# A change to a kernel

A Trainium2 kernel in raw Bass. Each change is traced through the code before it is run; then its result is given, and at the end why.

## The kernel

This version passes the check below. Parts that the changes do not touch are left out, as marked.

~~~python
import math
from contextlib import ExitStack
import concourse.bass as bass
from concourse import mybir
F32 = mybir.dt.float32
F16 = mybir.dt.float16
I32 = mybir.dt.int32
U32 = mybir.dt.uint32
ALU = mybir.AluOpType
ACT = mybir.ActivationFunctionType
X_AXIS = mybir.AxisListType.X
P = 128
# ... lines 13 to 15 left out
def build(nc, x, ctxT, mask, WqT, bq, Wk, bk, Wv, bv, w_routerT, gate_up, down, w_gateT, w_upT, w_downT,
          fm_wT, fm_b, fc_wT, fc_b, centroidsT, expert_biases, Ws_up, Ws_down, W_up, W_down, out):
    TOK, D = x.shape
    NB, _, S2 = ctxT.shape
    NT = TOK // P
    TPB = NT // NB
    KC = D // P
    SL = S2 - P
    QS = float(D) ** -0.5
    E0, _, F2 = gate_up.shape
    F0 = F2 // 2
    FC0 = F0 // P
    E1, _, F1 = W_up.shape
    TOP1 = 8
    HD = fm_b.shape[0]
    NH = D // HD
    FD = 2 * HD
    HG = P // FD
    NG = NH // HG
    NX0 = 32
    NX1 = 192
    assert NX0 >= E0 - 1 + TOK // P and NX1 >= E1 - 1 + TOK * TOP1 // P
    RING = 8
    GROUPS0, GROUPS1 = NX0 // RING, NX1 // RING
    scaled0 = nc.dram_tensor("scaled0", [TOK, D], F32).ap()
    routed0 = nc.dram_tensor("routed0", [NX0 * P, D], F32).ap()
    XW = D + 2 * E1
    PAY = 4
    SUMS = 8
    QROWS = P + TOK
    FAR = float(1 << 15)
# ... lines 47 to 52 stand in the diff
    with ctx:
        def sb(name, shape, dt=F32):
            return ctx.enter_context(nc.sbuf_tensor(name, shape, dt))
        sems = {}
        STEPS = {}
        for shared, names in (
            ("attention0_psum", ("xn1T_ps", "s0_ps", "p0T_ps", "attn0_ps")),
            ("ffn0_psum", ("lg0_ps", "gate0_ps", "rank0_ps", "up0_ps", "ffn0_ps")),
            ("attention0_sbuf", ("xn1T", "p0", "p0T")),
            ("ffn0_sbuf", ("sg0", "th0")),
            ("softmax0_steps", ("s0", "nm0", "rinv0")),
            ("norm2_steps", ("x1", "stats2", "mv2", "var2", "xn2")),
            ("router0_steps", ("lg0", "best0", "best_i0", "top0", "sel0", "sgd0", "score0", "xs0")),
            ("hidden0_steps", ("ha0", "h0")),
            ("counts0_steps", ("rank0", "sel_sum0")),
            ("projection1_psum", ("invT_ps", "fc_ps", "xn4T_ps", "lg1_ps", "ffn1_ps", "rank1_ps")),
            ("query1_psum", ("xn3T_ps", "qf_ps")),
            ("norm3_steps", ("x2", "stats3", "mv3", "var3", "xn3", "x2b")),
            ("norm4_steps", ("x3", "stats4", "mv4", "var4", "xn4")),
            ("router1_steps", ("hs1", "biased", "best1", "rep1", "sel1", "sig_d1", "place1", "sig1")),
            ("weights1_steps", ("w_exp1", "w_sig", "w_sel", "w_sum")),
            ("shares1_steps", ("w_sume", "w_inv")),
            ("keys1_steps", ("key1", "sel_sum1", "slots1", "slot1")),
# ... lines 76 to 78 left out
            ("gates1_steps", ("idx_y", "w_col")),
# ... lines 80 to 83 left out
                STEPS[name] = (shared, i + 1, len(names))
        LATER = {}
        for k in range(RING):
            LATER[f"x1_in{k}"] = (f"rows_out{k}", 16 * GROUPS0)
        for i in range(4):
            LATER[f"sums_in{i}"] = (f"w0_in{i}", 32 * NX0 // 4)
        for i, (name, loads) in enumerate((("ctx_in", NB + 6), ("mask_in", 1), ("ffn0_in", 4), ("small1_in", 6))):
            LATER[f"sums_in{4 + i}"] = (name, 16 * loads)
        for k in range(RING):
            LATER[f"placed{k}"] = (f"rows_in{k}", 16 * GROUPS0)
        for name, before in (("x1T_ps", "x0T_ps"), ("x1T", "x0T"), ("up1_ps", "eg0_ps"), ("w_now", "sg0x"), ("h1T", "e0T"),
                             ("dn1_ps", "dn0"), ("y1_1", "y0")):
            LATER[name] = (before, NX0)
        def S(name):
            name = STEPS[name][0] if name in STEPS else name
            name = LATER[name][0] if name in LATER else name
            if name not in sems:
                sems[name] = ctx.enter_context(nc.semaphore(name))
            return sems[name]
        def nth(name, n):
            if name in LATER:
                return n + LATER[name][1]
            if name not in STEPS:
# ... lines 107 to 112 stand in the diff
        ident = sb("ident", [P, P])
        tri = sb("tri", [P, P], F16)
        triinc = sb("triinc", [P, P], F16)
        ones16 = sb("ones16", [P, P], F16)
        ones_row = sb("ones_row", [1, P])
        iota16 = sb("iota16", [P, NX1], F16)
        step128 = sb("step128", [P, NT])
        token_id = sb("token_id", [P, NT])
        neg_half = sb("neg_half", [P, NT])
        stats = sb("stats", [P, 6])
        mv_all = sb("mv_all", [P, NT, 2])
        rstd_all = sb("rstd_all", [P, NT])
        mv = sb("mv", [P, 2])
        var_eps = sb("var_eps", [P, 1])
        rstd = sb("rstd", [P, 1])
        stats4 = sb("stats4", [P, 6])
        mv4 = sb("mv4", [P, 2])
        var4 = sb("var4", [P, 1])
        rstd4 = sb("rstd4", [P, 1])
        small = sb("small", [P, 64])
        yg_odd = sb("yg_odd", [P, D])
        rank = sb("rank", [P, NT, E0])
        sel = sb("sel", [P, NT, E1], F16)
# ... lines 136 to 139 left out
        ended = sb("ended", [P, NX1], F16)
# ... lines 141 to 147 left out
        expert_of = sb("expert_of", [1, NX1], I32)
# ... lines 149 to 153 left out
        pos1 = sb("pos1", [1, NX1])
# ... lines 155 to 157 left out
        row_of = sb("row_of", [1, NX1], I32)
        w_col = sb("w_col", [P, AHEAD])
        idx_y = sb("idx_y", [P, AHEAD], I32)
# ... lines 161 to 179 left out
        R = sb("R", [P, E1 * KC * P + E1 * D])
# ... lines 181 to 216 left out
        g0, y0 = r(RING, D), r(RING, D)
        x0T, sg0, e0T = r(2, KC, P), r(2, F0), r(2, FC0, P)
        key0 = r(NT, E0)
        head_at = r(HG, SL)
        one_lo0 = r(4 * P // 2).bitcast(F16).rearrange("p (k n) -> p k n", k=4)
        one_hi0 = r(4 * NX0 // 2).bitcast(F16).rearrange("p (k n) -> p k n", k=4)
        NUP = E1 * KC * F1
        w_up1 = R[:, 0:NUP].rearrange("p (e c f) -> p e c f", e=E1, c=KC)
        w_dn1 = R[:, NUP:NUP + E1 * D].rearrange("p (e d) -> p e d", e=E1)
        LATE = 24
        r = carver(R, NUP + (E1 - LATE) * D)
        prob = r(2, S2 * HG)
        probT, leftT = r(2, HG, P), r(2, P)
        ofT, oT, inv_wide = r(NG, P), r(NG, P), r(NH, FD)
        th1, hs1T = r(P), r(P)
        yg_even, xn3, xn3T, qf = r(D), r(D), r(KC, P), r(2, NG, P)
        q = carver(Q)
        kbd, vb, vl = q(NB, NH, S2), q(NB, NH, FD), q(NB, NH, FD)
        fcw, wsu, wsd, cen = q(NG, D), q(KC, F1), q(D), q(KC, E1)
        fcb, ebb = q(D), q(E1)
        fm2, fmr, fmc, fmk = q(2, P), q(P), q(1), q(1)
        xn4T = q(KC, P)
# ... lines 239 to 245 stand in the diff
        def bank(b):
            return PS[:, b, :]
        x_t = x.rearrange("(t p) d -> p t d", p=P)
        out_t = out.rearrange("(t p) d -> t p d", p=P)
        block = ctx.enter_context(nc.Block())
        def chunks(a):
            return a.rearrange("(c p) n -> p c n", p=P)
        def tile_loop(eng, body):
            body(0)
            with eng.Fori(1, NT - 1, 1) as t:
                body(t)
            body(NT - 1)
        def group_loop(eng, groups, body):
            body(0)
            with eng.Fori(1, groups - 1, 1) as n:
                body(n)
            body(groups - 1)
        def xn4(t):
            return pay[:, t % PAY, 0:D]
        def yg(u):
            return yg_odd[:, :] if u % 2 else yg_even
        def row(ap, t):
            return ap[:, bass.ts(t, 1), :].rearrange("p a d -> p (a d)")
        @block.sync
        def _(sp):
# ... lines 271 to 298 left out
            def load0(n, k):
# ... lines 300 to 302 left out
                e = sp.value_load(expert_of[0:1, bass.ts(j, 1)], min_val=0, max_val=E0 - 1)
                gu, dn = expert_w[k % WB]
                sp.dma_start(gu, gate_up[bass.ts(e, 1), :, :].rearrange("a (c p) f -> p (a c) f", p=P)).then_inc(S(f"w0_in{k % WB}"), 16)
                sp.dma_start(dn, down[bass.ts(e, 1), :, :].rearrange("a (c p) f -> p (a c) f", p=P)).then_inc(S(f"w0_in{k % WB}"), 16)
            def out0(n, k):
                sp.wait_ge(S("y0"), n * RING + k + 1)
                sp.dma_start(routed0[bass.ts(n * RING + k, P), :], y0[:, k]).then_inc(S(f"rows_out{k}"), 16)
# ... lines 310 to 318 left out
                out0(GROUPS0 - 1, k)
            sp.wait_ge(S("y0"), NX0)
            for k in range(RING):
                sp.wait_ge(S(f"rows_out{k}"), 16 * GROUPS0)
            sp.wait_ge(S("setup1_done"), 1)
            EB = 8
            for i in range(2):
                sp.wait_ge(S(f"yg{i}"), 16)
            for e in range(0, E1, EB):
                for c in range(KC):
                    sp.dma_start(w_up1[:, e:e + EB, c], W_up[e:e + EB, c * P:(c + 1) * P].rearrange("e p f -> p e f")).then_inc(S("w1_in"), 16)
            for e in range(0, E1, EB):
                if e == E1 - LATE:
                    sp.wait_ge(S("attention1_done"), 1)
                sp.dma_start(w_dn1[:, e:e + EB], W_down[e:e + EB].rearrange("e f d -> f e d")).then_inc(S("w1_in"), 16)
            for i in range(PAY):
                sp.wait_ge(S(f"queued{i}"), 16 * TOP1 * (NT // PAY))
            sp.wait_ge(S("pads_in"), 16 * NT)
            sp.wait_ge(S("row_of1"), nth("row_of1", 1))
            for j in range(NX1):
                if j % RING == 0:
                    _, at = nc.values_load_multi_w_load_instructions(row_of[0:1, j:j + RING], engines=(sp.engine,), min_val=0, max_val=E1 * QROWS - P,
# ... lines 341 to 347 stand in the diff
                sp.wait_ge(S(f"placed{k}"), nth(f"placed{k}", 16 * (NX1 // RING)))
            for t in range(NT):
                if t >= SUMS:
                    sp.wait_ge(S("final"), t - SUMS + 1)
                sp.dma_start(sums1[:, t % SUMS], routed1[DUMPS + t * P * TOP1:DUMPS + (t + 1) * P * TOP1, :].rearrange("(p k) d -> p k d", k=TOP1)).then_inc(S(f"sums_in{t % SUMS}"), 16)
            sp.wait_ge(S("out_stored"), 16 * NT)
        def route_counts(pe, E, NX, L):
            pe.wait_ge(S("sel_total"), L + 1)
            pe.matmul(bank(0)[0:E, 0:1], sel_sum[:, 0:E], ones16[:, 0:1], start=True, stop=True).then_inc(S("count_ps"), 1)
            pe.wait_ge(S("tiles"), 2 * (L + 1))
            pe.matmul(bank(1)[:, 0:E], tiles16[0:E, 1:1 + P], tri[0:E, 0:E], start=True, stop=True).then_inc(S("base_ps"), 1)
            pe.matmul(bank(2)[0:E, 0:1], triinc[0:E, 0:E], tiles16[0:E, 0:1], start=True, stop=True).then_inc(S("end_ps"), 1)
            pe.wait_ge(S("ended"), L + 1)
            pe.matmul(bank(3)[0:1, 0:NX], ones16[0:E, 0:1], ended[0:E, 0:NX], start=True, stop=True).then_inc(S("row_ps"), 1)
        def scalar_makes(k, L):
            return L == 1 and k % 2 == 1
        def route_vector(dve, key, one_lo, one_hi, E, NX, per, L):
            n = NT * per
            dve.wait_ge(S("count_ps"), nth("count_ps", L + 1))
            dve.tensor_copy(tiles_of[0:E, 0:1], bank(0)[0:E, 0:1]).then_inc(S("count"), 1)
            dve.wait_ge(S("count"), nth("count", L + 1))
            dve.tensor_scalar(small[0:E, 0:NT], step128[0:E, :], tiles_of[0:E, 0:1], 0.0, ALU.is_lt, ALU.add,
# ... lines 370 to 372 left out
            dve.tensor_scalar(tiles16[0:E, 1:1 + P], ones16[0:E, :], tiles_of[0:E, 1:2], None, ALU.mult).then_inc(S("tiles"), 1)
            dve.wait_ge(S("base_ps"), nth("base_ps", L + 1))
            dve.tensor_scalar(base[:, 0:E], bank(1)[:, 0:E], float(P), 1.0, ALU.mult, ALU.add).then_inc(S("base"), 1)
# ... lines 376 to 382 left out
            dve.tensor_tensor(key, key, sel[:, :, 0:E], ALU.mult).then_inc(S("key"), 1)
# ... lines 384 to 398 left out
            dve.tensor_scalar(slot_lo[:, 0:n], slot_hi[:, 0:n], -float(P), -1.0, ALU.mult, ALU.add).then_inc(S("lo_"), 1)
# ... lines 400 to 402 left out
            def pair4(i, t=None):
                for k in range(4):
# ... lines 405 to 407 left out
                    if not scalar_makes(k, L):
                        dve.tensor_scalar(one_lo[:, k, :], iota16[:, 0:P], slot_lo[:, bass.ts(m, 1)], None, ALU.is_equal).then_inc(S("one_lo"), 1)
                    tok = token_id[:, bass.ts(m if t is None else t, 1)]
                    dve.tensor_scalar(one_hi[:, k, 0:NX], iota16[:, 0:NX], slot_hi[:, bass.ts(m, 1)], tok, ALU.is_equal, ALU.mult).then_inc(S("one_hi"), 1)
# ... lines 412 to 426 left out
        def _(pe):
# ... lines 428 to 452 left out
            def xn1_T(u):
# ... lines 454 to 456 left out
                for c in range(KC):
                    i = pe.transpose(bank(0)[:, c * P:(c + 1) * P], xn1[:, c * P:(c + 1) * P], ident[:, :])
# ... lines 459 to 466 left out
            def probs0_T(u):
# ... lines 468 to 470 left out
                for c in range(2):
                    i = pe.transpose(bank(2)[:, c * P:(c + 1) * P], p0[:, c, :], ident[:, :])
# ... lines 473 to 480 left out
            def xn2_T(u):
# ... lines 482 to 484 left out
                for c in range(KC):
                    i = pe.transpose(bank(4)[:, c * P:(c + 1) * P], xn2[:, c * P:(c + 1) * P], ident[:, :])
# ... lines 487 to 586 left out
            def x0_T(n, k):
# ... lines 588 to 592 left out
                for c in range(KC):
                    i = pe.transpose(bank(4 + p)[:, c * P:(c + 1) * P], g0[:, k, c * P:(c + 1) * P], ident[:, :])
# ... lines 595 to 646 left out
            def xn3_T(u):
# ... lines 648 to 652 left out
                for c in range(KC):
                    i = pe.transpose(bank(5)[:, c * P:(c + 1) * P], xn3[:, c * P:(c + 1) * P], ident[:, :])
# ... lines 655 to 672 left out
            def probs1_T(t, g):
# ... lines 674 to 678 left out
                for h in range(HG):
                    i = pe.transpose(bank(4)[:, h * P:(h + 1) * P], prob[:, p].rearrange("p (k h) -> p h k", h=HG)[:, h, 0:P], ident[:, :])
# ... lines 681 to 687 left out
                pe.transpose(bank(5)[0:SL * HG, 0:P], prob[:, p, P * HG:S2 * HG], ident[:, :]).then_inc(S("leftT_ps"), 1)
# ... lines 689 to 702 left out
            def inv_T(t):
# ... lines 704 to 707 left out
                for g in range(NG):
                    i = pe.transpose(bank(7)[:, g * P:(g + 1) * P], inv_wide[:, HG * g:HG * (g + 1), :].rearrange("p h v -> p (h v)"), ident[:, :])
# ... lines 710 to 715 left out
            def xn4_T(t):
                pe.wait_ge(S("xn4"), nth("xn4", t + 1))
                for c in range(KC):
                    i = pe.transpose(bank(7)[:, c * P:(c + 1) * P], xn4(t)[:, c * P:(c + 1) * P], ident[:, :])
# ... lines 720 to 770 left out
            pe.wait_ge(S("vb"), NB)
            pe.wait_ge(S("vl"), NB)
            xn3_T(1)
            scores1(0, 0)
            scores1(0, 1)
            pe.wait_ge(S("consts1"), 1)
            for t in range(NT):
                attention1(t)
            t = NT - 1
            shared1(t - 1)
            ranks1(t - 1)
            inv_T(t)
            project(t)
            xn4_T(t)
            logits1(t)
            shared1(t)
            ranks1(t)
            pe.wait_ge(S("sel_total"), 2)
            pe.matmul(bank(0)[0:E1, 0:1], sel_sum[:, 0:E1], ones16[:, 0:1], start=True, stop=True).then_inc(S("count1_ps"), 1)
            pe.wait_ge(S("tiles1"), nth("tiles1", 1))
            pe.matmul(bank(1)[0:E1, 0:1], triinc[0:E1, 0:E1], tiles16[0:E1, 0:1], start=True, stop=True).then_inc(S("end1_ps"), 1)
            pe.wait_ge(S("active1"), nth("active1", 1))
# ... lines 793 to 836 stand in the diff
                n = NT // 4
                if i == 1:
                    act.wait_ge(S("x_in"), 16)
                    act.wait_ge(S("ctx_in"), 16 * (NB + 6))
                act.dma_start(X[:, n * i:n * i + n, :], x_t[:, n * i:n * i + n, :]).then_inc(S("x_in"), 16)
            for b in range(NB):
                for m in range(KC):
                    act.wait_ge(S("qk_ps"), KC * b + m + 1)
                    act.activation(qk[:, b, m, :], bank(4 + 2 * b + m)[:, 0:S2], ACT.Copy, scale=QS).then_inc(S("qk"), 1)
            for b in range(NB):
                act.wait_ge(S("bqk_ps"), b + 1)
                act.activation(bqk[0:1, b, :], bank(b)[0:1, 0:S2], ACT.Copy, scale=QS).then_inc(S("bqk"), 1)
            def xn1_T(u):
                act.wait_ge(S("xn1T_ps"), nth("xn1T_ps", u + 1))
                if some(u):
                    act.wait_ge(S("s0_ps"), nth("s0_ps", u))
                act.activation(xn1T.rearrange("p c n -> p (c n)"), bank(0)[:, 0:D], ACT.Copy).then_inc(S("xn1T"), 1)
            def probs0(u):
                act.wait_ge(S("nm0"), nth("nm0", u + 1))
                if some(u):
                    act.wait_ge(S("p0T_ps"), nth("p0T_ps", u))
                if some(u):
                    act.wait_ge(S("rinv0"), nth("rinv0", u))
                act.activation(p0.rearrange("p c n -> p (c n)")[:, 0:S2], s0, ACT.Exp, bias=nm0[:, :], accum_out=rsum[:, :]).then_inc(S("p0"), 1)
            def probs0_T(u):
# ... lines 862 to 864 left out
                act.activation(p0T.rearrange("p c n -> p (c n)"), bank(2)[:, 0:2 * P], ACT.Copy).then_inc(S("p0T"), 1)
            def xn2_T(u):
# ... lines 867 to 869 left out
                act.activation(xn2T.rearrange("p c n -> p (c n)"), bank(4)[:, 0:D], ACT.Copy).then_inc(S("xn2T"), 1)
            def score0(t):
# ... lines 872 to 874 left out
                act.activation(sg_e[:, 0:1], best[:, 0:1], ACT.Exp, scale=-1.0).then_inc(S("sg0"), 1)
            def gate0(t):
# ... lines 877 to 879 left out
                act.activation(th0, bank(5), ACT.Tanh, scale=0.5).then_inc(S("th0"), 1)
# ... lines 881 to 902 left out
            act.activation(fmc, bank(5)[:, 0:1], ACT.Copy).then_inc(S("fmc"), 1)
# ... lines 904 to 924 left out
            def x0_T(n, k):
# ... lines 926 to 929 left out
                act.activation(x0T[:, k % 2].rearrange("p c n -> p (c n)"), bank(4 + k % 2)[:, 0:D], ACT.Copy).then_inc(S("x0T"), 1)
            def silu0(n, k):
# ... lines 932 to 935 left out
                act.activation(sg0[:, k % 2], bank(k % 2), ACT.Silu).then_inc(S("sg0x"), 1)
# ... lines 937 to 945 left out
            def xn3_T(u):
# ... lines 947 to 949 left out
                act.activation(xn3T.rearrange("p c n -> p (c n)"), bank(5)[:, 0:D], ACT.Copy).then_inc(S("xn3T"), 1)
# ... lines 951 to 963 left out
            def probs1_T(t, g):
# ... lines 965 to 967 left out
                act.activation(leftT[0:SL * HG, g % 2], bank(5)[0:SL * HG, 0:P], ACT.Copy).then_inc(S("leftT"), 1)
            def xn4_T(t):
                act.wait_ge(S("xn4T_ps"), nth("xn4T_ps", t + 1))
                act.activation(xn4T.rearrange("p c n -> p (c n)"), bank(7)[:, 0:D], ACT.Copy).then_inc(S("xn4T"), 1)
            def oT_out(t):
# ... lines 973 to 975 left out
                act.activation(oT.rearrange("p g n -> p (g n)"), bank(6), ACT.Copy).then_inc(S("oT"), 1)
            def logits1(t):
# ... lines 978 to 980 left out
                act.activation(th1, bank(7)[:, E1:E1 + P], ACT.Tanh, scale=0.5).then_inc(S("th1"), 1)
                act.activation(row(weight, t), bank(7)[:, 0:E1], ACT.Exp, scale=-1.0).then_inc(S("aff"), 1)
# ... lines 983 to 991 left out
                probs1_T(t, 1)
                probs1(t, 3)
                probs1_T(t, 2)
                if t + 1 < NT:
                    probs1(t + 1, 0)
                probs1_T(t, 3)
                if t >= 1:
                    xn4_T(t - 1)
                    logits1(t - 1)
                if t + 1 < NT:
                    probs1(t + 1, 1)
            for b in range(1, NB):
                key_exps(b)
                value_exps(b)
            xn3_T(0)
            features(0)
            for b in range(1, NB):
                left_exps(b)
            probs1(0, 0)
            probs1(0, 1)
            for t in range(NT):
                attention1(t)
# ... lines 1014 to 1043 stand in the diff
        @block.vector
        def _(dve):
            dve.memset(ones16[:, :], 1.0).then_inc(S("dve_const"), 1)
            dve.memset(ones_row[:, :], 1.0).then_inc(S("dve_const"), 1)
            dve.memset(neg_half[:, :], -0.5).then_inc(S("neg_half"), 1)
            dve.memset(fm2, 0.0).then_inc(S("zeroed"), 1)
            dve.memset(pads[:, :], 0.0).then_inc(S("pads_made"), 1)
            dve.memset(p0, 0.0).then_inc(S("dve_const"), 1)
            dve.memset(v0[:, :, 1, :], 0.0).then_inc(S("dve_const"), 1)
            dve.memset(sel_sum[:, :], 0.0).then_inc(S("dve_const"), 1)
            def stats1(i):
                dve.wait_ge(S("x_in"), 16 if i == 0 else 64)
                part = range(NT // 4 * i, NT // 4 * (i + 1))
                for t in part:
                    dve.bn_stats(weight[:, t, 0:6], X[:, t, :]).then_inc(S("stats1"), 1)
                for t in part:
                    dve.wait_ge(S("stats1"), t + 1)
                    dve.bn_aggr(mv_all[:, t, :], weight[:, t, 0:6]).then_inc(S("mv1"), 1)
                dve.wait_ge(S("mv1"), part[-1] + 1)
                dve.tensor_scalar(rstd_all[:, part[0]:part[-1] + 1], mv_all[:, part[0]:part[-1] + 1, 1], LN_EPS, None, ALU.add).then_inc(S("var1"), 1)
            dve.wait_ge(S("dve_const"), 5)
            dve.wait_ge(S("ctx_in"), 16 * (NB + 6))
            for b in range(NB):
# ... lines 1067 to 1071 left out
            def norm1(u):
                if some(u):
                    dve.wait_ge(S("xn1T_ps"), nth("xn1T_ps", u))
                dve.tensor_scalar(xn1, row(X, u), row(mv_all, u)[:, 0:1], rstd_all[:, bass.ts(u, 1)], ALU.subtract, ALU.mult).then_inc(S("xn1"), 1)
            def softmax0(u, m):
# ... lines 1077 to 1079 left out
                dve.scalar_tensor_tensor(s0, row(msk, m), MASKED, bank(1)[:, 0:S2], ALU.mult, ALU.add).then_inc(S("s0"), 1)
                dve.wait_ge(S("s0"), nth("s0", u + 1))
                dve.tensor_reduce(nm0[:, :], s0, X_AXIS, ALU.max, negate=True).then_inc(S("nm0"), 1)
            def residual1(u):
# ... lines 1084 to 1087 left out
                dve.scalar_tensor_tensor(row(X, u), bank(3)[:, 0:D], rinv[:, :], row(X, u), ALU.mult, ALU.add).then_inc(S("x1"), 1)
# ... lines 1089 to 1098 left out
            def norm_apply(t, name, dst):
                dve.wait_ge(S("rstd" + name), t + 1)
                dve.tensor_scalar(dst, row(X, t), mv[:, 0:1], rstd[:, :], ALU.subtract, ALU.mult).then_inc(S("xn" + name), 1)
# ... lines 1102 to 1105 left out
            def router0(t):
# ... lines 1107 to 1129 left out
                dve.tensor_scalar(xs0, xn2, sg_d[:, 1:2], None, ALU.mult).then_inc(S("xs0"), 1)
# ... lines 1131 to 1134 left out
            def gated0(t):
                dve.wait_ge(S("th0"), nth("th0", t + 1))
                dve.scalar_tensor_tensor(a0, th0, 1.0, bank(5), ALU.add, ALU.mult).then_inc(S("ha0"), 1)
            def hidden0(t):
# ... lines 1139 to 1142 left out
                dve.scalar_tensor_tensor(h0.rearrange("p c n -> p (c n)"), a0, 0.5, bank(6), ALU.mult, ALU.mult).then_inc(S("h0"), 1)
# ... lines 1144 to 1190 left out
            for a in range(2):
                i = dve.tensor_scalar(fmv[:, a, :, 1, :], fmv[:, a, :, 0, :], -1.0, None, ALU.mult)
            fmrv = fmr[0:1, :].rearrange("p (h s e) -> p h s e", s=2, e=HD)
            dve.tensor_scalar(fmrv[:, :, 1, :], fmrv[:, :, 1, :], -1.0, None, ALU.mult).then_inc(S("fm_row"), 1)
# ... lines 1195 to 1199 left out
            def own_left(b):
                dve.wait_ge(S("vl"), b + 1)
                dve.wait_ge(S("head_of"), 1)
                for h in range(HG):
                    own = vl[0:SL * HG, b, :, :].rearrange("p (g h) v -> p g h v", h=HG)[:, :, h, :]
                    dve.tensor_scalar(own, own, head_of[0:SL * HG, h:h + 1], None, ALU.mult).then_inc(S("vl_own"), 1)
            own_left(0)
            def hidden_x0(n, k):
# ... lines 1208 to 1213 left out
                dve.tensor_tensor(e0T[:, p].rearrange("p c n -> p (c n)"), sg0[:, p], bank(2 + p), ALU.mult).then_inc(S("e0T"), 1)
# ... lines 1215 to 1219 left out
                dve.tensor_copy(y0[:, k], bank(6 + k % 2)[:, 0:D]).then_inc(S("y0"), 1)
# ... lines 1221 to 1257 left out
            def heads(t):
# ... lines 1259 to 1262 left out
                dve.tensor_tensor(ofT.rearrange("p g n -> p (g n)"), oT.rearrange("p g n -> p (g n)"), bank(7), ALU.mult).then_inc(S("of"), 1)
# ... lines 1264 to 1275 left out
            def norm4(t):
# ... lines 1277 to 1279 left out
                dve.tensor_scalar(xn4(t), row(X, t), mv4[:, 0:1], rstd4[:, :], ALU.subtract, ALU.mult).then_inc(S("xn4"), 1)
            def router1(t):
# ... lines 1282 to 1286 left out
                dve.scalar_tensor_tensor(hs1T, th1, 1.0, bank(7)[:, E1:E1 + P], ALU.add, ALU.mult).then_inc(S("hs1"), 1)
# ... lines 1288 to 1304 left out
            def back_end1(t):
                dve.wait_ge(S("rank1_ps"), nth("rank1_ps", t + 1))
                dve.scalar_tensor_tensor(row(X, t), bank(7)[:, 0:D], 0.5, row(X, t), ALU.mult, ALU.add).then_inc(S("x3s"), 1)
                if some(t):
                    dve.wait_ge(S("slots1"), nth("slots1", t))
                dve.tensor_tensor(keys1[:, :], bank(7)[:, D:D + E1], row(sel, t), ALU.mult).then_inc(S("key1"), 1)
# ... lines 1311 to 1387 left out
            dve.scalar_tensor_tensor(active1[0:E1, :], iota16[0:E1, :], bank(1)[0:E1, 0:1], began1[0:E1, :], ALU.is_lt, ALU.mult).then_inc(S("active1"), 1)
            dve.tensor_tensor(origin, region0[:, :], count, ALU.add).then_inc(S("origin1"), 1)
            step("origin1")
            dve.scalar_tensor_tensor(first, bank(1)[0:E1, 0:1], -float(P), origin, ALU.mult, ALU.add).then_inc(S("first1"), 1)
# ... lines 1392 to 1394 left out
            dve.tensor_tensor(row_at[0:1, :], bank(0)[0:1, 0:NX1], pos1[:, :], ALU.add).then_inc(S("row1"), 1)
            step("row1")
            dve.tensor_scalar(row_of[:, :], row_at[0:1, :], 0.0, None, ALU.max).then_inc(S("row_of1"), 1)
            dve.tensor_copy(expert_of[:, :], bank(2)[0:1, 0:NX1]).then_inc(S("expert_of1"), 1)
            step("expert_of1")
            def weight_sum(t):
                dve.tensor_scalar(row(weight, t), row(weight, t), 1.0, None, ALU.add).then_inc(S("w_exp1"), 1)
                dve.wait_ge(S("w_exp1"), nth("w_exp1", t + 1))
                dve.reciprocal(row(weight, t), row(weight, t)).then_inc(S("w_sig"), 1)
                dve.wait_ge(S("w_sig"), nth("w_sig", t + 1))
                dve.tensor_tensor(row(weight, t), row(weight, t), row(sel, t), ALU.mult).then_inc(S("w_sel"), 1)
                dve.wait_ge(S("w_sel"), nth("w_sel", t + 1))
                dve.tensor_reduce(rstd_all[:, t:t + 1], row(weight, t), X_AXIS, ALU.add).then_inc(S("w_sum"), 1)
            def shares():
                dve.wait_ge(S("w_sum"), nth("w_sum", NT))
                dve.tensor_scalar(rstd_all[:, :], rstd_all[:, :], 1e-8, None, ALU.add).then_inc(S("w_sume"), 1)
                dve.wait_ge(S("w_sume"), nth("w_sume", 1))
                dve.reciprocal(rstd_all[:, :], rstd_all[:, :]).then_inc(S("w_inv"), 1)
            def places(j, e):
                k, a = j % RING, j % AHEAD
                dve.wait_ge(S(f"x1_in{k}"), nth(f"x1_in{k}", 16 * (j // RING + 1)))
                if j >= AHEAD:
                    dve.wait_ge(S(f"placed{k}"), nth(f"placed{k}", 16 * (j // RING - 1)))
# ... lines 1418 to 1434 stand in the diff
                return list(e)
# ... lines 1436 to 1452 stand in the diff
                dve.wait_ge(S(f"sums_in{t % SUMS}"), nth(f"sums_in{t % SUMS}", 16 * (t // SUMS + 1)))
                part = sums1[:, t % SUMS]
                for i, k in enumerate((TOP1 // 2, TOP1 // 4, TOP1 // 8)):
                    dve.tensor_tensor(part[:, 0:k], part[:, 0:k], part[:, k:2 * k], ALU.add).then_inc(S("summed"), 1)
                    dve.wait_ge(S("summed"), 3 * t + i + 1)
                dve.scalar_tensor_tensor(X[:, t, :], part[:, 0], rstd_all[:, t:t + 1], X[:, t, :], ALU.mult, ALU.add).then_inc(S("final"), 1)
        @block.gpsimd
        def _(pool):
            pool.memset(ident[:, :], 0.0).then_inc(S("pool_const"), 1)
            pool.memset(tri[:, :], 0.0).then_inc(S("pool_const"), 1)
            pool.memset(triinc[:, :], 0.0).then_inc(S("pool_const"), 1)
            pool.memset(head_at, 0.0).then_inc(S("pool_const"), 1)
            pool.wait_ge(S("pool_const"), 4)
            pool.affine_select(out=head_at, in_=head_at, compare_op=ALU.not_equal, fill=1.0, base=0, pattern=[[-1, HG], [-HG, SL]], channel_multiplier=1).then_inc(S("pool_const"), 1)
            pool.affine_select(out=ident[:, :], in_=ident[:, :], compare_op=ALU.not_equal, fill=1.0, base=0, pattern=[[-1, P]], channel_multiplier=1).then_inc(S("pool_const"), 1)
            pool.affine_select(out=tri[:, :], in_=tri[:, :], compare_op=ALU.is_ge, fill=1.0, base=0, pattern=[[-1, P]], channel_multiplier=1).then_inc(S("pool_const"), 1)
            pool.affine_select(out=triinc[:, :], in_=triinc[:, :], compare_op=ALU.is_gt, fill=1.0, base=0, pattern=[[-1, P]], channel_multiplier=1).then_inc(S("pool_const"), 1)
            pool.iota(iota16[:, :], pattern=[[1, NX1]], base=0, channel_multiplier=0, allow_small_or_imprecise_dtypes=True).then_inc(S("pool_const"), 1)
            pool.iota(step128[:, :], pattern=[[P, NT]], base=0, channel_multiplier=0, allow_small_or_imprecise_dtypes=True).then_inc(S("pool_const"), 1)
            pool.iota(token_id[:, :], pattern=[[P, NT]], base=0, channel_multiplier=1, allow_small_or_imprecise_dtypes=True).then_inc(S("pool_const"), 1)
            pool.wait_ge(S("pool_const"), 11)
            pool.sem_inc(S("consts"), 1)
            pool.memset(key_l[:, :], float(P + 1)).then_inc(S("keys_const"), 1)
            pool.memset(key_r[:, :], 1.0).then_inc(S("keys_const"), 1)
            pool.iota(pos1[:, :], pattern=[[P, NX1]], base=-int(FAR), channel_multiplier=0, allow_small_or_imprecise_dtypes=True).then_inc(S("pool_const1"), 1)
# ... lines 1478 to 1507 left out
            def gathers(i, L, src, dst, before):
                for s in range(2):
# ... lines 1510 to 1513 left out
                    pool.tensor_copy(idx8[:, s, :], token_of[:, bass.ts(n, RING)]).then_inc(S(f"idx{L}"), 1)
                    pool.wait_ge(S(f"idx{L}"), n + 1)
                    for k in range(RING):
# ... lines 1517 to 1519 left out
                        pool.indirect_dma_start(out=dst[:, k, :], out_offset=None, in_=src,
                                                in_offset=bass.IndirectOffsetOnAxis(ap=idx8[:, s, k:k + 1], axis=0)).then_inc(S(f"rows_in{k}"), 16)
# ... lines 1522 to 1528 left out
            def gather_y0(u):
                if u >= 2:
                    pool.wait_ge(S("x2"), nth("x2", u - 1))
                pool.indirect_dma_start(out=yg(u), out_offset=None, in_=routed0, in_offset=bass.IndirectOffsetOnAxis(ap=slot_i[:, u:u + 1], axis=0)).then_inc(S(f"yg{u % 2}"), 16)
            def queue_rows(t, at, count):
                pool.wait_ge(S("slot1"), nth("slot1", t + 1))
                pool.wait_ge(S("sig1"), nth("sig1", t + 1))
                for k in range(at, at + count):
                    pool.indirect_dma_start(out=queue1, out_offset=bass.IndirectOffsetOnAxis(ap=slot1[:, t * TOP1 + k:t * TOP1 + k + 1], axis=0),
# ... lines 1538 to 1547 left out
                    pool.wait_ge(S("invT_ps"), nth("invT_ps", t))
                pool.tensor_copy(inv_wide, inv[:, :].unsqueeze(2).broadcast_to([P, NH, FD])).then_inc(S("inv_wide"), 1)
            def in_step(t, g):
                if t < NT:
                    pool.wait_ge(S("nmax"), NG * t + g + 1)
            for t in range(NT + 3):
                if 1 <= t <= NT:
                    widen(t - 1)
                if t >= 3:
                    queue_rows(t - 3, 4, 2)
                    in_step(t, 2)
                    queue_rows(t - 3, 6, 2)
                if t + 2 < NT:
                    power("3", t + 2)
                if t + 4 < NT:
                    gather_y0(t + 4)
                if 2 <= t < NT + 2:
                    in_step(t, 3)
                    queue_rows(t - 2, 0, 2)
                if 1 <= t <= NT:
                    power4(t - 1)
                if 2 <= t < NT + 2:
                    in_step(t + 1, 0)
# ... lines 1571 to 1577 stand in the diff
def _layout(inputs):
    import numpy as np
    a = {k: np.asarray(v) for k, v in inputs.items()}
    named = {
        "x": a["x"].reshape(-1, a["x"].shape[-1]),
        "ctxT": a["ctx_1024"].transpose(0, 2, 1),
        "mask": a["mask_SxS2_fk1"],
        "WqT": a["L0_xattn_Wq"].T, "bq": a["L0_xattn_bq"].reshape(-1, P).T,
        "Wk": a["L0_xattn_Wk"], "bk": a["L0_xattn_bk"].reshape(-1, P).T,
        "Wv": a["L0_xattn_Wv"], "bv": a["L0_xattn_bv"],
        "w_routerT": a["L0_ffn_w_router"].T,
        "gate_up": a["L0_ffn_gate_up_proj"], "down": a["L0_ffn_down_proj"],
        "w_gateT": a["L0_ffn_w_gate"].T, "w_upT": a["L0_ffn_w_up"].T, "w_downT": a["L0_ffn_w_down"].T,
        "fm_wT": a["L1_xattn_fm_w"].T, "fm_b": a["L1_xattn_fm_b"],
        "fc_wT": a["L1_xattn_fc_w"].T, "fc_b": a["L1_xattn_fc_b"],
        "centroidsT": a["L1_ffn_centroids"].T, "expert_biases": a["L1_ffn_expert_biases"],
        "Ws_up": a["L1_ffn_Ws_up"], "Ws_down": a["L1_ffn_Ws_down"],
        "W_up": a["L1_ffn_W_up"], "W_down": a["L1_ffn_W_down"],
    }
    return {k: np.ascontiguousarray(v) for k, v in named.items()}
def kernel(**inputs):
    import concourse.bacc as bacc
    from concourse.bass_utils import run_bass_kernel_spmd as run
# ... lines 1601 to 1609 left out
~~~

## The check

Each version is built for the chip and then run in the instruction-level simulator with its race detector on. The run must end, and the outputs must be finite and agree with the reference within bounds. A version can fail by a data race, a semaphore race, a deadlock, NaN or inf, wrong values, a read of memory that it has not written, or a refusal by the build. The simulator fills memory that was never written with NaN and refuses most reads of bytes that still belong to an earlier tile.

## Change 1, to the kernel above

~~~diff
--- before.py
+++ after.py
@@ -47,6 +47,7 @@
     DUMPS = RING * P
     AHEAD = 16
     HELD = 24
+    PAIRS1 = NX1 // 2
     queue1 = nc.dram_tensor("queue1", [E1 * QROWS, XW], F32).ap()
     routed1 = nc.dram_tensor("routed1", [DUMPS + TOK * TOP1, D], F32).ap()
     ctx = ExitStack()
@@ -107,6 +108,8 @@
                 return n
             _, step, steps = STEPS[name]
             return n * steps + (step - steps)
+        def scaled(j):
+            return j // 4 * 2 + j % 2 + 1
         def some(n):
             return not (isinstance(n, int) and n <= 0)
         X = sb("X", [P, NT, D])
@@ -239,7 +242,7 @@
         pay = q(PAY, XW)
         q = carver(Q)
         g1, y1 = q(RING, XW), q(RING, D)
-        x1T, w_now, h1T = q(2, KC, P), q(2, KC, F1), q(4, P)
+        x1T, w_now, h1T = q(2, 2 * KC, P), q(4, KC, F1), q(4, 2, P)
         active1, began1, row_at = q(NX1), q(NX1), q(NX1)
         sums1 = R[:, 0:SUMS * TOP1 * D].rearrange("p (n k d) -> p n k d", n=SUMS, k=TOP1)
         PS = ctx.enter_context(nc.psum_tensor("PS", [P, 8, BANK], F32))
@@ -341,7 +344,7 @@
                                                                      skip_runtime_bounds_check_because="the row names whole tiles of the regions alone")
                 k = j % RING
                 if j >= RING:
-                    sp.wait_ge(S("x1T_ps"), nth("x1T_ps", j - RING + 1))
+                    sp.wait_ge(S("x1T_ps"), nth("x1T_ps", (j - RING) // 2 + 1))
                     sp.wait_ge(S("w_col"), nth("w_col", j - RING + 1))
                 sp.dma_start(g1[:, k, :], queue1[bass.ds(at[k], P), :]).then_inc(S(f"x1_in{k}"), 16)
             for k in range(RING):
@@ -793,44 +796,47 @@
             pe.matmul(bank(2)[:, 0:NX1], expert_rep[:, :], active1[0:E1, :], start=True, stop=True).then_inc(S("expert1_ps"), 1)
             pe.wait_ge(S("shift1"), nth("shift1", 1))
             pe.matmul(bank(0)[0:1, 0:NX1], tiles_of[0:E1, 3:4], active1[0:E1, :], start=True, stop=True).then_inc(S("row1_ps"), 1)
-            def x1_T(j):
-                k = j % RING
-                pe.wait_ge(S(f"x1_in{k}"), nth(f"x1_in{k}", 16 * (j // RING + 1)))
-                for c in range(KC):
-                    i = pe.transpose(bank(j % 2)[:, c * P:(c + 1) * P], g1[:, k, c * P:(c + 1) * P], ident[:, :])
-                i.then_inc(S("x1T_ps"), 1)
+            def x1_T(i):
+                for j in (2 * i, 2 * i + 1):
+                    k, a = j % RING, j % 2
+                    pe.wait_ge(S(f"x1_in{k}"), nth(f"x1_in{k}", 16 * (j // RING + 1)))
+                    for c in range(KC):
+                        last = pe.transpose(bank(i % 2)[:, (KC * a + c) * P:(KC * a + c + 1) * P], g1[:, k, c * P:(c + 1) * P], ident[:, :])
+                last.then_inc(S("x1T_ps"), 1)
             def experts(at):
                 _, e = nc.values_load_multi_w_load_instructions(expert_of[0:1, at:at + HELD], engines=(pe.engine,), min_val=0, max_val=E1 - 1,
                                                                 skip_runtime_bounds_check_because="the row names experts alone")
                 return list(e)
-            def up1(j):
-                p = j % 2
-                pe.wait_ge(S("x1T"), nth("x1T", j + 1))
-                pe.wait_ge(S("w_now"), nth("w_now", j + 1))
-                if j >= 2:
-                    pe.wait_ge(S("h1T"), nth("h1T", j - 1))
-                for c in range(KC):
-                    i = pe.matmul(bank(2 + p)[:, 0:P], w_now[:, p, c, :], x1T[:, p, c, :], start=(c == 0), stop=(c == KC - 1))
-                i.then_inc(S("up1_ps"), 1)
-            def down1(j, e):
-                pe.wait_ge(S("h1T"), nth("h1T", j + 1))
-                if j >= 2:
-                    pe.wait_ge(S(f"y1_{j % 2}"), nth(f"y1_{j % 2}", j // 2))
-                pe.matmul(bank(6 + j % 2)[:, 0:D], h1T[:, j % 4, :], w_dn1[:, bass.ts(e, 1), :], start=True, stop=True).then_inc(S("dn1_ps"), 1)
+            def up1(i):
+                pe.wait_ge(S("x1T"), nth("x1T", i + 1))
+                pe.wait_ge(S("w_now"), nth("w_now", 2 * i + 2))
+                if i >= 2:
+                    pe.wait_ge(S("h1T"), nth("h1T", i - 1))
+                for a in range(2):
+                    for c in range(KC):
+                        last = pe.matmul(bank(2 + i % 2)[:, a * P:(a + 1) * P], w_now[:, (2 * i + a) % 4, c, :], x1T[:, i % 2, KC * a + c, :], start=(c == 0), stop=(c == KC - 1))
+                last.then_inc(S("up1_ps"), 1)
+            def down1(i, e):
+                pe.wait_ge(S("h1T"), nth("h1T", i + 1))
+                if i >= 4:
+                    pe.wait_ge(S(f"y1_{i % 2}"), nth(f"y1_{i % 2}", scaled(2 * (i - 4) + 1)))
+                for a in range(2):
+                    last = pe.matmul(bank(4 + i % 4)[:, a * D:(a + 1) * D], h1T[:, i % 4, a, :], w_dn1[:, bass.ts(e[a], 1), :], start=True, stop=True)
+                last.then_inc(S("dn1_ps"), 1)
             pe.wait_ge(S("w1_in"), 16 * (E1 // 8) * (KC + 1))
             pe.wait_ge(S("expert_of1"), nth("expert_of1", 1))
             e = experts(0)
             x1_T(0)
             x1_T(1)
-            for j in range(NX1 + 2):
-                if j % HELD == HELD - 1 and j + 1 < NX1:
-                    e += experts(j + 1)
-                if j < NX1:
-                    up1(j)
-                if j + 2 < NX1:
-                    x1_T(j + 2)
-                if j >= 2:
-                    down1(j - 2, e[j - 2])
+            for i in range(PAIRS1 + 2):
+                if (2 * i + 2) % HELD == 0 and i + 1 < PAIRS1:
+                    e += experts(2 * i + 2)
+                if i < PAIRS1:
+                    up1(i)
+                if i + 2 < PAIRS1:
+                    x1_T(i + 2)
+                if i >= 2:
+                    down1(i - 2, e[2 * i - 4:2 * i - 2])
         @block.scalar
         def _(act):
             for i in range(4):
@@ -1014,30 +1020,31 @@
             oT_out(NT - 1)
             xn4_T(NT - 1)
             logits1(NT - 1)
-            def x1_T(j):
-                act.wait_ge(S("x1T_ps"), nth("x1T_ps", j + 1))
-                act.activation(x1T[:, j % 2].rearrange("p c n -> p (c n)"), bank(j % 2)[:, 0:D], ACT.Copy).then_inc(S("x1T"), 1)
-            def silu1(j):
-                act.wait_ge(S("up1_ps"), nth("up1_ps", j + 1))
-                if j >= 4:
-                    act.wait_ge(S("dn1_ps"), nth("dn1_ps", j - 3))
-                act.activation(h1T[:, j % 4, :], bank(2 + j % 2)[:, 0:P], ACT.Silu).then_inc(S("h1T"), 1)
+            def x1_T(i):
+                act.wait_ge(S("x1T_ps"), nth("x1T_ps", i + 1))
+                act.activation(x1T[:, i % 2].rearrange("p c n -> p (c n)"), bank(i % 2), ACT.Copy).then_inc(S("x1T"), 1)
+            def silu1(i):
+                act.wait_ge(S("up1_ps"), nth("up1_ps", i + 1))
+                if i >= 4:
+                    act.wait_ge(S("dn1_ps"), nth("dn1_ps", i - 3))
+                act.activation(h1T[:, i % 4].rearrange("p a n -> p (a n)"), bank(2 + i % 2)[:, 0:2 * P], ACT.Silu).then_inc(S("h1T"), 1)
             def out_x1(j):
-                k = j % RING
-                act.wait_ge(S("dn1_ps"), nth("dn1_ps", j + 1))
+                k, i = j % RING, j // 2
+                act.wait_ge(S("dn1_ps"), nth("dn1_ps", i + 1))
                 act.wait_ge(S("w_col"), nth("w_col", j + 1))
                 if j >= RING:
                     act.wait_ge(S(f"placed{k}"), nth(f"placed{k}", 16 * (j // RING)))
-                act.activation(y1[:, k], bank(6 + j % 2)[:, 0:D], ACT.Copy, scale=w_col[:, j % AHEAD:j % AHEAD + 1]).then_inc(S("y1_0"), 1)
+                act.activation(y1[:, k], bank(4 + i % 4)[:, j % 2 * D:(j % 2 + 1) * D], ACT.Copy, scale=w_col[:, j % AHEAD:j % AHEAD + 1]).then_inc(S("y1_0"), 1)
             x1_T(0)
             x1_T(1)
-            for j in range(NX1 + 2):
-                if j < NX1:
-                    silu1(j)
-                if j + 2 < NX1:
-                    x1_T(j + 2)
-                if j >= 2 and j % 2 == 0:
-                    out_x1(j - 2)
+            for i in range(PAIRS1 + 2):
+                if i < PAIRS1:
+                    silu1(i)
+                if i + 2 < PAIRS1:
+                    x1_T(i + 2)
+                if i >= 2 and i % 2 == 0:
+                    out_x1(2 * (i - 2))
+                    out_x1(2 * (i - 2) + 1)
             for t in range(NT):
                 act.wait_ge(S("final"), t + 1)
                 act.dma_start(out_t[t], X[:, t, :]).then_inc(S("out_stored"), 16)
@@ -1418,17 +1425,17 @@
                 dve.tensor_scalar(idx_y[:, a:a + 1], g1[:, k, bass.ds(e + (D + E1), 1)].bitcast(I32), dump_at[:, k:k + 1], None, ALU.max).then_inc(S("idx_y"), 1)
                 dve.tensor_copy(w_col[:, a:a + 1], g1[:, k, bass.ds(e + D, 1)]).then_inc(S("w_col"), 1)
             def weights_up(j, e):
-                if j >= 2:
-                    dve.wait_ge(S("up1_ps"), nth("up1_ps", j - 1))
-                dve.tensor_copy(w_now[:, j % 2].rearrange("p c f -> p (c f)"),
+                if j >= 4:
+                    dve.wait_ge(S("up1_ps"), nth("up1_ps", j // 2 - 1))
+                dve.tensor_copy(w_now[:, j % 4].rearrange("p c f -> p (c f)"),
                                 w_up1[:, bass.ts(e, 1)].rearrange("p o c f -> p (o c f)")).then_inc(S("w_now"), 1)
             def out_x1(j):
                 k = j % RING
-                dve.wait_ge(S("dn1_ps"), nth("dn1_ps", j + 1))
+                dve.wait_ge(S("dn1_ps"), nth("dn1_ps", j // 2 + 1))
                 if j >= RING:
                     dve.wait_ge(S(f"placed{k}"), nth(f"placed{k}", 16 * (j // RING)))
                 dve.wait_ge(S("w_col"), nth("w_col", j + 1))
-                dve.tensor_scalar(y1[:, k], bank(6 + j % 2)[:, 0:D], w_col[:, j % AHEAD:j % AHEAD + 1], None, ALU.mult).then_inc(S("y1_1"), 1)
+                dve.tensor_scalar(y1[:, k], bank(4 + j // 2 % 4)[:, j % 2 * D:(j % 2 + 1) * D], w_col[:, j % AHEAD:j % AHEAD + 1], None, ALU.mult).then_inc(S("y1_1"), 1)
             def experts(at):
                 _, e = nc.values_load_multi_w_load_instructions(expert_of[0:1, at:at + HELD], engines=(dve.engine,), min_val=0, max_val=E1 - 1,
                                                                 skip_runtime_bounds_check_because="the row names experts alone")
@@ -1436,17 +1443,21 @@
             dve.wait_ge(S("w1_in"), 16 * (E1 // 8) * (KC + 1))
             e = experts(0)
             weights_up(0, e[0])
-            for j in range(NX1 + 3):
-                if j < NX1:
-                    places(j, e[j % HELD])
-                    if j % HELD == HELD - 1 and j + 1 < NX1:
-                        e = experts(j + 1)
-                if j + 1 < NX1:
-                    weights_up(j + 1, e[(j + 1) % HELD])
-                if j >= 3 and j % 2 == 0:
-                    out_x1(j - 3)
-                if j % 10 == 9 and j // 10 < NT:
-                    weight_sum(j // 10)
+            weights_up(1, e[1])
+            for i in range(PAIRS1 + 3):
+                for j in (2 * i, 2 * i + 1):
+                    if j < NX1:
+                        places(j, e[j])
+                if (2 * i + 2) % HELD == 0 and i + 1 < PAIRS1:
+                    e += experts(2 * i + 2)
+                if i + 1 < PAIRS1:
+                    weights_up(2 * i + 2, e[2 * i + 2])
+                    weights_up(2 * i + 3, e[2 * i + 3])
+                if i >= 3 and i % 2 == 0:
+                    out_x1(2 * (i - 3))
+                    out_x1(2 * (i - 3) + 1)
+                if i % 5 == 4 and i // 5 < NT:
+                    weight_sum(i // 5)
             shares()
             dve.wait_ge(S("w_inv"), nth("w_inv", 1))
             for t in range(NT):
@@ -1571,7 +1582,7 @@
                     queue_rows(t - 2, 2, 2)
             for j in range(NX1):
                 k, a = j % RING, j % AHEAD
-                pool.wait_ge(S(f"y1_{j % 2}"), nth(f"y1_{j % 2}", j // 2 + 1))
+                pool.wait_ge(S(f"y1_{j // 2 % 2}"), nth(f"y1_{j // 2 % 2}", scaled(j)))
                 pool.indirect_dma_start(out=routed1, out_offset=bass.IndirectOffsetOnAxis(ap=idx_y[:, a:a + 1], axis=0),
                                         in_=y1[:, k], in_offset=None).then_inc(S(f"placed{k}"), 16)
 _OUT = ((2, 1024, 256), "float32")
~~~

### Trace

**Step 1. Hunks in order.**
- `PAIRS1 = NX1 // 2` is 96. `scaled(j)` gives a per-parity count for `y1_0`/`y1_1`.
- The Q carve: `x1T` grows to `q(2, 2 * KC, P)`, `w_now` to `q(4, KC, F1)`, `h1T` to `q(4, 2, P)`. `active1, began1, row_at` follow them and so move.
- sync: the `x1T_ps` threshold now counts pairs.
- PE: `x1_T`, `up1`, `down1` run per pair; banks 0-1, 2-3 and 4-7.
- ACT: copy, silu and output per pair; even pairs are output here.
- DVE: `weights_up` uses four slots; odd pairs are output here; expert values accumulate in `e`.
- pool: the `y1` wait uses pair parity.

Sizes: the output shape gives D = 256 and TOK = 2048, so KC = 2 and NT = 16. E1 = 64 fits the NX1 assertion (63 + 128 = 191) and is assumed here. Then XW = 384, and F1 is 128.

**Step 2. Do the transposes and x1T slots hold?** `x1_T(0)` puts j=0 in columns 0-255 of bank 0 and j=1 in 256-511, filling the 512-column bank. The increment is on the last transpose, and PE completes in order. ACT copies 512 columns into a 512-element slot. `x1_T(2)` rewrites bank 0 after `up1(0)` waited `x1T` for 1, so the copy is finished. ACT `x1_T(2)` rewrites slot 0 after `silu1(0)` waited `up1_ps` for 1. Last: i=93 issues `x1_T(95)`, rows 190 and 191. This is ordered.

**Step 3. Does the second `start=True` in a bank spoil the first group?** The Trainium skill's PSUM page says that `first_mm` clears bits over the bank, not data. In `up1`, group a=0 ends before a=1 starts, and columns 0-127 are not written again. In `down1` each group is one matmul. Nothing accumulates across the clear.

**Step 4. w_now and h1T reuse.** `weights_up(4)` waits `up1_ps` for `4 // 2 - 1` = 1: pair 0, the last user of slots 0 and 1. j=5 also gives 1; j=190 gives 94, pair 93, the last user of slots 2 and 3. `up1(i)` waits `w_now` for 2i+2, covering both copies. `silu1(4)` waits `dn1_ps` for 1, freeing h slot 0. `up1(2)` waits `h1T` for 1, freeing bank 2. The offsets of NX0 in `LATER` concern earlier increments and still apply.

**Step 5. Output banks and counts.** Pair 4 uses bank 4, and waits `y1_0` for `scaled(1)` = 0+1+1 = 2: both outputs of pair 0. Pair 5 waits `y1_1` for `scaled(3)` = 2, both of pair 1. Pair 95 waits for `scaled(183)` = 45*2+1+1 = 92, the total through odd pair 91. Pool: j=0→1, 1→2, 4→3, 5→4 on `y1_0`; j=2→1, 3→2 on `y1_1`. Each semaphore is met by one engine in its order. ACT outputs pair 94 at i=96; DVE outputs pair 95 at i=98. ACT reads banks 4 and 6, DVE 5 and 7, so those two never meet.

**Step 6. Can it stall?** sync j=8 needs `x1T_ps` 1 and `w_col` 1, both available after the first pair. DVE `places(16)` at i=8 needs row 0 placed; ACT outputs pair 0 at its i=2, needing `up1(2)`, whose weights come at DVE i=1. `down1(i)` at PE trip i+2 needs pair i-4, output by DVE at trip i-1 or ACT at trip i-2. Those need PE only up to earlier trips. No cycle appears.

**Step 7. Expert values.** At i=11 both engines load 24-47. DVE then uses `e[24]`, `e[25]`. PE still needs `e[18]` to `e[23]`, so 30 values live against 27 before. PE already accumulated its list in the passing code. The register limit is not stated; no fault can be named.

**Step 8. Where do the moved tiles land in Q?** In floats: g1 0-3072, y1 -5120, x1T -6144, w_now -7168, h1T -8192, active1 -8384, began1 -8576, row_at -8768. Before, the last three stood at 6656-7232.

First carve: let K be the size of `kbd`, 2·NH·S2. Then vb, vl, fcw, wsu, wsd, cen, fcb, ebb, fm2, fmr, fmc, fmk and xn4T add 4674, and `pay` spans K+4674 to K+6210. Q's own size is left out.

HD is not printed. With HD = 32, NH = 8, HG = 2, and the 128 partitions of `SL * HG` allow S2 up to 192. At S2 = 192, K = 3072 and `pay` is 7746-9282: slot 1 is 8130-8514 and slot 2 is 8514-8898. The new active1 and began1 then lie on slots 1 and 2, and row_at on slot 2. The old place ended at 7232, below `pay`. At S2 = 160 `pay` starts at 7234, also just clear of the old place and under the new one.

**Step 9. Is anything still reading `pay` when `active1` is written?** The `queue_rows` scatters send a tile's `pay` row to `queue1`; their source line is left out, but `xn4(t)` lives in `pay` and the `queued{i}` semaphores count 8 per tile. Slots 1 and 2 last hold t=13 and t=14. Pool issues the last rows of t=14 at its trip 17. The printed wait for all of them is in sync: `sp.wait_ge(S(f"queued{i}"), 16 * TOP1 * (NT // PAY))`. It guards the loads of g1, and so x1T and h1T.

DVE writes `active1` on the chain `tiles1`, `end1_ps`, with no printed `queued` wait. That chain follows slot computation, not the scatters, and `row_of1`, which comes after `row_at`, is itself a later wait of sync. DVE lines 1311 to 1387 are left out; a wait there would close this. The DMA page of the skill gives only the completion semaphore as order. On the printed lines the write and the scatter read are unordered.

**Step 10. The other geometry.** With HD = 16, K exceeds 4096, so `pay` starts above 8770 and the three tiles fall on wsu, wsd or nearby constants, whose PE reads finish before `end1_ps`. That layout would be clean. Yet HG = 4 would need more than 512 score columns per group, beyond one bank, so HD = 32 fits the code better.

**Step 11. Weighing.** The pair pipeline, counts and banks are consistent. The one serious exposure is `active1`, `began1` and `row_at` sliding onto `pay` slots whose scatters may be in flight. It rests on the unprinted HD and unprinted DVE waits. The forecast is a data race, with a pass as the close alternative.

Verdict before the run: it fails with a data race (chance of passing: 42 in 100).

### Result

The version passed the check. It also gave the right result on a Trainium2 chip.

## Why change 1 passed

A near version failed with a data race:

~~~text
PsumBankConflict: PSUM bank conflict (core 0): DVE READ(PS) and the earlier Activation READ(PS) both use PSUM bank 4, partitions 0-31, and nothing orders them: the earlier instruction is Activation instruction #633 and engine DVE is only synchronized with Activation instructions through #628.
Prior Instruction I-10699 : ACT Activation wait:S[gates1_steps]>=2 out=[dt.float32@Q_set+3072:[[11264, 128], [1, 256]]] in=[dt.float32@PS_set+2048:[[4096, 128], [1, 256]], 0, dt.float32@w_col_set:[[16, 128], [1, 1]], 0] func=ActivationFunctionType.Copy  update:S[y1_0]++1
[cut]
~~~

From that version to this one:

~~~diff
--- before.py
+++ after.py
@@ -109,4 +109,6 @@
             _, step, steps = STEPS[name]
             return n * steps + (step - steps)
+        def scaled(j):
+            return j // 4 * 2 + j % 2 + 1
         def some(n):
             return not (isinstance(n, int) and n <= 0)
@@ -818,6 +820,5 @@
                 pe.wait_ge(S("h1T"), nth("h1T", i + 1))
                 if i >= 4:
-                    pe.wait_ge(S("y1_0"), nth("y1_0", i - 3))
-                    pe.wait_ge(S("y1_1"), nth("y1_1", i - 3))
+                    pe.wait_ge(S(f"y1_{i % 2}"), nth(f"y1_{i % 2}", scaled(2 * (i - 4) + 1)))
                 for a in range(2):
                     last = pe.matmul(bank(4 + i % 4)[:, a * D:(a + 1) * D], h1T[:, i % 4, a, :], w_dn1[:, bass.ts(e[a], 1), :], start=True, stop=True)
@@ -1034,5 +1035,5 @@
                 if j >= RING:
                     act.wait_ge(S(f"placed{k}"), nth(f"placed{k}", 16 * (j // RING)))
-                act.activation(y1[:, k], bank(4 + i % 4)[:, 0:D], ACT.Copy, scale=w_col[:, j % AHEAD:j % AHEAD + 1]).then_inc(S("y1_0"), 1)
+                act.activation(y1[:, k], bank(4 + i % 4)[:, j % 2 * D:(j % 2 + 1) * D], ACT.Copy, scale=w_col[:, j % AHEAD:j % AHEAD + 1]).then_inc(S("y1_0"), 1)
             x1_T(0)
             x1_T(1)
@@ -1042,6 +1043,7 @@
                 if i + 2 < PAIRS1:
                     x1_T(i + 2)
-                if i >= 2:
+                if i >= 2 and i % 2 == 0:
                     out_x1(2 * (i - 2))
+                    out_x1(2 * (i - 2) + 1)
             for t in range(NT):
                 act.wait_ge(S("final"), t + 1)
@@ -1434,5 +1436,5 @@
                     dve.wait_ge(S(f"placed{k}"), nth(f"placed{k}", 16 * (j // RING)))
                 dve.wait_ge(S("w_col"), nth("w_col", j + 1))
-                dve.tensor_scalar(y1[:, k], bank(4 + j // 2 % 4)[:, D:2 * D], w_col[:, j % AHEAD:j % AHEAD + 1], None, ALU.mult).then_inc(S("y1_1"), 1)
+                dve.tensor_scalar(y1[:, k], bank(4 + j // 2 % 4)[:, j % 2 * D:(j % 2 + 1) * D], w_col[:, j % AHEAD:j % AHEAD + 1], None, ALU.mult).then_inc(S("y1_1"), 1)
             def experts(at):
                 _, e = nc.values_load_multi_w_load_instructions(expert_of[0:1, at:at + HELD], engines=(dve.engine,), min_val=0, max_val=E1 - 1,
@@ -1452,5 +1454,6 @@
                     weights_up(2 * i + 2, e[2 * i + 2])
                     weights_up(2 * i + 3, e[2 * i + 3])
-                if i >= 3:
+                if i >= 3 and i % 2 == 0:
+                    out_x1(2 * (i - 3))
                     out_x1(2 * (i - 3) + 1)
                 if i % 5 == 4 and i // 5 < NT:
@@ -1580,5 +1583,5 @@
             for j in range(NX1):
                 k, a = j % RING, j % AHEAD
-                pool.wait_ge(S(f"y1_{j % 2}"), nth(f"y1_{j % 2}", j // 2 + 1))
+                pool.wait_ge(S(f"y1_{j // 2 % 2}"), nth(f"y1_{j // 2 % 2}", scaled(j)))
                 pool.indirect_dma_start(out=routed1, out_offset=bass.IndirectOffsetOnAxis(ap=idx_y[:, a:a + 1], axis=0),
                                         in_=y1[:, k], in_offset=None).then_inc(S(f"placed{k}"), 16)
~~~

The easiest place to break is the shared `down1` bank. Two rows now fill one bank, `bank(4 + i % 4)[:, a * D:(a + 1) * D]`, and two engines empty the banks.

What keeps it right is `if i >= 2 and i % 2 == 0:` with two `out_x1` calls on ACT, and `if i >= 3 and i % 2 == 0:` with `2 * (i - 3)` on DVE. ACT takes even pairs (banks 4, 6) and DVE odd pairs (banks 5, 7).

The near version had ACT read `[:, 0:D]` and DVE `[:, D:2 * D]` of every pair's bank, both released by the same `dn1_ps` count. The message names the pair. I-10699 reads `PS_set+2048`, bank 4, after `S[gates1_steps]>=2`, so it is row 0; DVE's read of bank 4 is unordered with it.

The rule is in the message and the Trainium skill's PSUM page: two engines, even both reading disjoint columns, collide in one bank and quadrant.

The counts follow the new split. `scaled` gives pool 1, 2 for rows 0, 1 on `y1_0` and for rows 2, 3 on `y1_1`. `down1(4)` waits `y1_0` for `scaled(1)` = 2, both reads of bank 4. The kernel before the change was protected by `bank(6 + j % 2)`: ACT on 6, DVE on 7.

The trace in hindsight. Steps 8 to 11 went wrong. Step 8 says "HD is not printed", then takes HD = 32 and S2 = 192 and places `active1` on `pay`; step 10 prefers that layout by assuming that a group's scores fit one bank, though `scores1` is not printed. Step 9 supplies the race from the absence of a printed `queued` wait.

The run reported no such race. Whether the tiles miss `pay` or a wait orders them, no printed line decides. Step 10's own other layout ended clean, so the code supported an open question, not a forecast of a data race.

Step 5 was right: "ACT reads banks 4 and 6, DVE 5 and 7". It gave this one sentence and did not state that two reads in one bank would collide, which was the risk the change had to avoid; the two `i % 2 == 0` lines showed it closed. The recounts in steps 4 to 7 (1, 2, 92, 94 and 30 values) hold. The suspected `pay` race was not reported in the passing version.

To carry over. When a change packs two results into one PSUM bank and two engines empty the results, check that each bank has one reading engine at a time, reads against reads included, and recount every wait that counted by the old split.
